# Two-layer recurrent kernel on hand-written semaphores: PSUM layout of the layer-0 gates

A Trainium2 kernel in raw Bass, reviewed for correctness before it was run.

## The reference

~~~python
import numpy as np
import jax
import jax.numpy as jnp
def _softmax(x, axis=-1):
    return jax.nn.softmax(x, axis=axis)
def _gelu(x):
    return jax.nn.gelu(x, approximate=True)
def _silu(x):
    return jax.nn.silu(x)
def _sigmoid(x):
    return jax.nn.sigmoid(x)
def _layernorm(x, axis=-1, eps=1e-05):
    m = jnp.mean(x, axis=axis, keepdims=True)
    v = jnp.var(x, axis=axis, keepdims=True)
    return (x - m) / jnp.sqrt(v + eps)
def _scatter_add(tgt, idx, src, axis=0):
    return tgt.at[idx].add(src)
def _segment_sum(src, seg, n):
    return jax.ops.segment_sum(src, seg, n)
kernel_name = 'mk_cond_resid_d2_seqx_r8_c2f0b0'
def setup_inputs(seed: int=0):
    np.random.seed(seed)
    _w = jnp.asarray
    def _rec_inputs():
        import jax
        import jax.numpy as jnp
        _rk = jax.random.key(seed)
        x = -0.000125 + 0.9999 * jax.random.normal(jax.random.fold_in(_rk, 1), (32, 128, 128), jnp.float32)
        _lenS = 128 - jax.random.randint(jax.random.fold_in(_rk, 7), (32,), 0, max(1, 128 // 4) + 1, jnp.int32)
        _lenS2 = 128 - jax.random.randint(jax.random.fold_in(_rk, 8), (32,), 0, max(1, 128 // 4) + 1, jnp.int32)
        cond_1024 = -0.00493535 + 1.00056 * jax.random.normal(jax.random.fold_in(_rk, 11), (32, 128), jnp.float32)
        return (x, cond_1024)
    x, cond_1024 = _rec_inputs()
    def _L0_cond_setup():
        import jax, jax.numpy as jnp
        import numpy as np
        import math
        N, T, D, H = (64, 64, 128, 128)
        key = jax.random.key(seed)
        k1, k2, k3, k4 = jax.random.split(key, 4)
        x = jax.random.normal(k1, (N, T, D), dtype=jnp.float32)
        h0 = jax.random.normal(k2, (N, H), dtype=jnp.float32)
        Wx = jax.random.normal(k3, (D, 4 * H), dtype=jnp.float32) / math.sqrt(D)
        Wh = jax.random.normal(k4, (H, 4 * H), dtype=jnp.float32) / math.sqrt(H)
        b = jnp.zeros((4 * H,), dtype=jnp.float32)
        return {'x': x, 'h0': h0, 'Wx': Wx, 'Wh': Wh, 'b': b}
    _L0_cond_all = _L0_cond_setup()
    _L0_cond_in = {k: v for k, v in _L0_cond_all.items() if k in ('Wx', 'Wh', 'b')}
    del _L0_cond_all
    def _L1_cond_setup():
        import jax, jax.numpy as jnp
        from jax import lax
        import numpy as np
        B, T, U = (64, 64, 128)
        key = jax.random.key(seed)
        k1, k2, k3 = jax.random.split(key, 3)
        x = jax.random.normal(k1, (B, T, U), dtype=jnp.float32)
        h0 = jax.random.normal(k2, (B, U), dtype=jnp.float32)
        limit = float(np.sqrt(6.0 / (2 * U + 2 * U)))
        weight = jax.random.uniform(k3, (2 * U, 2 * U), minval=-limit, maxval=limit, dtype=jnp.float32)
        bias = jnp.zeros((2 * U,), dtype=jnp.float32)
        return {'x': x, 'h0': h0, 'weight': weight, 'bias': bias}
    _L1_cond_all = _L1_cond_setup()
    _L1_cond_in = {k: v for k, v in _L1_cond_all.items() if k in ('weight', 'bias')}
    del _L1_cond_all
    return {'x': x, 'cond_1024': cond_1024, 'L0_cond_Wx': _L0_cond_in['Wx'], 'L0_cond_Wh': _L0_cond_in['Wh'], 'L0_cond_b': _L0_cond_in['b'], 'L1_cond_weight': _L1_cond_in['weight'], 'L1_cond_bias': _L1_cond_in['bias']}
def reference(x, cond_1024, L0_cond_Wx, L0_cond_Wh, L0_cond_b, L1_cond_weight, L1_cond_bias):
    import jax
    import jax.numpy as jnp
    def _L0_cond_ref(x, h0, Wx, Wh, b):
        import jax, jax.numpy as jnp
        import numpy as np
        import math
        N, T, D, H = (64, 64, 128, 128)
        Hdim = h0.shape[1]
        xW = jnp.einsum('ntd,dg->ntg', x, Wx) + b
        def step(carry, xw_t):
            prev_h, prev_c = carry
            a = xw_t + prev_h @ Wh
            i = jax.nn.sigmoid(a[:, :Hdim])
            f = jax.nn.sigmoid(a[:, Hdim:2 * Hdim])
            o = jax.nn.sigmoid(a[:, 2 * Hdim:3 * Hdim])
            g = jnp.tanh(a[:, 3 * Hdim:])
            next_c = f * prev_c + i * g
            next_h = o * jnp.tanh(next_c)
            return ((next_h, next_c), next_h)
        c0 = jnp.zeros_like(h0)
        _, hs = jax.lax.scan(step, (h0, c0), jnp.swapaxes(xW, 0, 1))
        return jnp.swapaxes(hs, 0, 1)
    def _L1_cond_ref(x, h0, weight, bias):
        import jax, jax.numpy as jnp
        from jax import lax
        import numpy as np
        B, T, U = (64, 64, 128)
        units = h0.shape[-1]
        def step(h, xt):
            cell_inputs = jnp.concatenate([xt, h], axis=-1)
            m = cell_inputs @ weight + bias
            g_act = m[:, :units]
            c_act = m[:, units:]
            c = jnp.tanh(c_act)
            g = jax.nn.sigmoid(g_act + 1.0)
            h_new = g * h + (1.0 - g) * c
            return (h_new, h_new)
        xs = jnp.swapaxes(x, 0, 1)
        _, ys = lax.scan(step, h0, xs)
        return jnp.swapaxes(ys, 0, 1)
    x = x + _L0_cond_ref(x, cond_1024, L0_cond_Wx, L0_cond_Wh, L0_cond_b)
    x = x + _L1_cond_ref(x, cond_1024, L1_cond_weight, L1_cond_bias)
    return x
_drawn_inputs = setup_inputs
def setup_inputs(seed=0):
    import zlib
    import numpy as np
    out = dict(_drawn_inputs(seed))
    spreads = {'L0_cond_b': (0.0, 0.1), 'L1_cond_bias': (0.0, 0.1)}
    factors = {}
    for name, (base, spread) in spreads.items():
        noise = np.random.default_rng([zlib.crc32(name.encode()), seed]).standard_normal(out[name].shape)
        drawn = base * np.exp(spread * noise) if base else spread * noise
        out[name] = jnp.asarray(drawn.astype(out[name].dtype))
    for name, factor in factors.items():
        out[name] = (out[name] * factor).astype(out[name].dtype)
    return out
~~~

## The kernel before

This version failed with a data race:

~~~text
PsumBankConflict: PSUM bank conflict (core 0): Activation READ(a0_0) and the earlier PE WRITE(a0_0) both use PSUM bank 0, partitions 0-31, and nothing orders them: the earlier instruction is PE instruction #11 and engine Activation is only synchronized with PE instructions through #10. Two engines may not access one 2048-byte PSUM bank within the same 32-partition quadrant at the same time, reads included and whether or not their bytes overlap (here partitions 0-127 on PE and 0-127 on Activation): the bank is one single-ported RAM per partition and the hardware does not arbitrate. On trn2 the NEFF runs to completion and NRT reports TRAINIUM_NC_ERROR_TYPE_PSUM_COLLISION (NRT_EXEC_COMPLETED_WITH_ERR, code 1004), a colliding read can return corrupted data and a colliding Activation or DVE write is mostly dropped; measured for every pairing of a PE write, an Activation read or write and a DVE read or write in one block, clean across quadrants and across banks. Order the two with a semaphore wait, or put them on different banks. (neuron-cc's scheduler fences such pairs, in a pass concourse does not run; Tile serializes the accesses to each PSUM bank.)
Prior Instruction I-247 :  PE Matmult out=[dt.float32@a0_0_set:[[512, 128], [1, 32]]] in=[dt.float32@hT_set+224:[[256, 128], [1, 32]], dt.float32@wh_s_set:[[512, 128], [1, 128]]] start_tensor_calc=False stop_tensor_calc=True tile_size=(128, 128) tile_position=(0, 0)  update:S[o_summed]++1
[cut]
~~~

~~~python
import concourse.bass as bass
from concourse import mybir
from contextlib import ExitStack
F32 = mybir.dt.float32
BF16 = mybir.dt.bfloat16
ALU = mybir.AluOpType
ACT = mybir.ActivationFunctionType
P = 128
N = 32
T = 128
GS = 4
GROUPS = T // GS
BODY = 2 * GS
LAG = GS
GATES = ("o", "i", "f", "g")
SOURCE = {"i": 0, "f": 1, "o": 2, "g": 3}
NG = len(GATES)
def two_layer_recurrence(nc, x, h_first, wx, wh, b0, w1, b1, out):
    x_g = x.rearrange("n (g t) d -> g t n d", t=GS)
    out_g = out.rearrange("n (g t) d -> g t n d", t=GS)
    ctx = ExitStack()
    with ctx:
        def sb(name, shape, dt=F32):
            return ctx.enter_context(nc.sbuf_tensor(name, shape, dt))
        def bank(name):
            return ctx.enter_context(nc.psum_tensor(name, [P, 512], F32))
        def sem(name):
            return ctx.enter_context(nc.semaphore(name))
        x_rows = sb("x_rows", [P, 2, P])
        cond_rows = sb("cond_rows", [N, P])
        wx_raw = sb("wx_raw", [P, NG * P])
        wh_raw = sb("wh_raw", [P, NG * P])
        w1_raw = sb("w1_raw", [P, 2, 2 * P])
        bias_rows = sb("bias_rows", [P, P])
        wx_s = sb("wx_s", [P, NG, P])
        wh_s = sb("wh_s", [P, NG, P])
        w1_s = sb("w1_s", [P, 2, 2, P])
        rest_mid = sb("rest_mid", [P, P])
        rest_low = sb("rest_low", [P, P])
        part = sb("part", [P, 3, P], BF16)
        bias_lhs = sb("bias_lhs", [P, P], BF16)
        pick_sum = sb("pick_sum", [P, 6])
        pick = sb("pick", [P, 6], BF16)
        ident = sb("ident", [P, P])
        xT = sb("xT", [P, 2, GS, N])
        x1T = sb("x1T", [P, 2, GS, N])
        hT = sb("hT", [P, BODY, N])
        uT = sb("uT", [P, BODY, N])
        sumT = sb("sumT", [P, GS, N])
        acts = sb("acts", [P, 2, (NG + 1) * N])
        pair = sb("pair", [P, 2 * N])
        tanh_c = sb("tanh_c", [P, 2, N])
        acts1 = sb("acts1", [P, 2, 2 * N])
        diff = sb("diff", [P, N])
        gated = sb("gated", [P, N])
        out_rows = sb("out_rows", [P, 2, P])
        a0 = [bank(f"a0_{i}") for i in range(2)]
        a1 = [bank(f"a1_{i}") for i in range(2)]
        xT_ps = bank("xT_ps")
        out_ps = bank("out_ps")
        x_in = [sem(f"x_in{i}") for i in range(2)]
        cond_in = sem("cond_in")
        wx_in, wh_in, w1_in, b_in = sem("wx_in"), sem("wh_in"), sem("w1_in"), sem("b_in")
        out_stored = [sem(f"out_stored{i}") for i in range(2)]
        ident_zero, ident_ready = sem("ident_zero"), sem("ident_ready")
        rows_zero = sem("rows_zero")
        wx_ready, wh_ready, w1_ready = sem("wx_ready"), sem("wh_ready"), sem("w1_ready")
        bias_step, bias_ready = sem("bias_step"), sem("bias_ready")
        cond_turned = sem("cond_turned")
        ifg_summed, o_summed = sem("ifg_summed"), sem("o_summed")
        ifg_ready, o_ready = sem("ifg_ready"), sem("o_ready")
        pair_ready, cell_ready, tanh_c_ready = sem("pair_ready"), sem("cell_ready"), sem("tanh_c_ready")
        h_ready = sem("h_ready")
        a1_summed, acts1_ready = sem("a1_summed"), sem("acts1_ready")
        diff_ready, gated_ready = sem("diff_ready"), sem("gated_ready")
        u_ready = sem("u_ready")
        x_turned, xT_ready, x1_ready = sem("x_turned"), sem("xT_ready"), sem("x1_ready")
        sum_ready, out_turned, out_ready = sem("sum_ready"), sem("out_turned"), sem("out_ready")
        block = ctx.enter_context(nc.Block())
        def a0_step(j):
            o = (j % GS) * NG * N
            return a0[j // GS % 2][:, o:o + NG * N]
        def a1_step(j):
            o = (j % GS) * 2 * N
            return a1[j // GS % 2][:, o:o + 2 * N]
        def schedule(eng, body):
            body(0, True, False)
            with eng.Fori(BODY, T - BODY, BODY) as s0:
                body(s0, False, False)
            body(T - BODY, False, True)
        @block.gpsimd
        def _(pool):
            nc.gpsimd.memset(bias_rows[:, :], 0.0).then_inc(ident_zero, 1)
            nc.gpsimd.memset(ident[:, :], 0.0).then_inc(ident_zero, 1)
            pool.wait_ge(ident_zero, 2)
            nc.gpsimd.affine_select(out=ident[:, :], in_=ident[:, :], compare_op=ALU.not_equal, fill=1.0,
                                    base=0, pattern=[[-1, P]], channel_multiplier=1).then_inc(ident_ready, 1)
            nc.gpsimd.affine_select(out=bias_rows[:, :], in_=bias_rows[:, :], compare_op=ALU.not_equal,
                                    fill=1.0, base=-6, pattern=[[0, P]],
                                    channel_multiplier=1).then_inc(rows_zero, 1)
        @block.sync
        def _(sp):
            def load_x(g, slot):
                for t in range(GS):
                    sp.dma_start(x_rows[t * N:(t + 1) * N, slot, :], x_g[g, t]).then_inc(x_in[slot], 16)
            def store_out(g, slot):
                for t in range(GS):
                    sp.dma_start(out_g[g, t], out_rows[t * N:(t + 1) * N, slot, :]).then_inc(out_stored[slot], 16)
            load_x(0, 0)
            sp.dma_start(wx_raw[:, :], wx).then_inc(wx_in, 16)
            sp.dma_start(w1_raw[:, :, :], w1.rearrange("(h k) n -> k h n", h=2)).then_inc(w1_in, 16)
            load_x(1, 1)
            def body(s0, first, last):
                g0 = s0 // GS if isinstance(s0, int) else s0 // GS
                for c in range(2):
                    s = s0 + c * GS
                    if not (last):
                        sp.wait_ge(x_turned, s + 2 * GS)
                        load_x(g0 + c + 3, (c + 1) % 2) if not (last) else None
                    if not first:
                        sp.wait_ge(out_ready, s - GS)
                        store_out(g0 + c - 2, c)
            body(0, True, False)
            with sp.Fori(BODY, T - 2 * BODY, BODY) as s0:
                body(s0, False, False)
            for s in range(T - 2 * BODY, T, GS):
                g = s // GS
                if g + 3 < GROUPS:
                    sp.wait_ge(x_turned, s + 2 * GS)
                    load_x(g + 3, (g + 1) % 2)
                sp.wait_ge(out_ready, s - GS)
                store_out(g - 2, g % 2)
            for g in range(GROUPS, GROUPS + 2):
                sp.wait_ge(out_ready, GS * (g - 1))
                store_out(g - 2, g % 2)
            for c in range(2):
                sp.wait_ge(out_stored[c], 16 * GS * GROUPS // 2)
        @block.tensor
        def _(pe):
            def turn_x(slot):
                nc.tensor.transpose(xT_ps[:, 0:P], x_rows[:, slot, :], ident[:, :]).then_inc(x_turned, GS)
            def bias0(c):
                nc.tensor.matmul(a0[c][:, :].rearrange("p (t g n) -> p t g n", t=GS, g=NG), bias_lhs[:, :],
                                 pick[:, 0:NG].unsqueeze(1).unsqueeze(3).to_broadcast([P, GS, NG, N]),
                                 start=True, stop=False, skip_group_check=True)
            def project0(c, q):
                nc.tensor.matmul(a0[c][:, :].rearrange("p (t g n) -> p t g n", t=GS, g=NG)[:, :, q, :],
                                 wx_s[:, q, :], xT[:, c, :, :], start=False, stop=False, skip_group_check=True)
            def bias1(c):
                nc.tensor.matmul(a1[c][:, 0:GS * 2 * N].rearrange("p (t g n) -> p t g n", t=GS, g=2),
                                 bias_lhs[:, :],
                                 pick[:, NG:NG + 2].unsqueeze(1).unsqueeze(3).to_broadcast([P, GS, 2, N]),
                                 start=True, stop=False, skip_group_check=True)
            def project1(c, q):
                nc.tensor.matmul(a1[c][:, 0:GS * 2 * N].rearrange("p (t g n) -> p t g n", t=GS, g=2)[:, :, q, :],
                                 w1_s[:, 0, q, :], x1T[:, c, :, :], start=False, stop=False,
                                 skip_group_check=True)
            def layer0(s, j):
                pe.wait_ge(h_ready, s + 1)
                for q in (1, 2, 3, 0):
                    mm = nc.tensor.matmul(a0_step(j)[:, q * N:(q + 1) * N], wh_s[:, q, :],
                                          hT[:, (j - 1) % BODY, :], start=False, stop=True,
                                          skip_group_check=True)
                    if q == 3:
                        mm.then_inc(ifg_summed, 1)
                mm.then_inc(o_summed, 1)
            def layer1(r, j):
                pe.wait_ge(u_ready, r + 1)
                for q in range(2):
                    mm = nc.tensor.matmul(a1_step(j)[:, q * N:(q + 1) * N], w1_s[:, 1, q, :],
                                          uT[:, (j - 1) % BODY, :], start=False, stop=True,
                                          skip_group_check=True)
                mm.then_inc(a1_summed, 1)
            def start_layer1_group(r, c):
                pe.wait_ge(x1_ready, r + GS)
                bias1(c)
                project1(c, 0)
                project1(c, 1)
            pe.wait_ge(ident_ready, 1)
            pe.wait_ge(cond_in, 16)
            nc.tensor.transpose(out_ps[:, 0:N], cond_rows[:, :], ident[0:N, 0:N]).then_inc(cond_turned, 1)
            pe.wait_ge(x_in[0], 16 * GS)
            turn_x(0)
            pe.wait_ge(bias_ready, 1)
            bias0(0)
            pe.wait_ge(wx_ready, 1)
            pe.wait_ge(xT_ready, GS)
            for q in range(NG):
                project0(0, q)
            pe.wait_ge(wh_ready, 1)
            def body(s0, first, last):
                for j in range(BODY):
                    s, c, k = s0 + j, j // GS, j % GS
                    other = (c + 1) % 2
                    more = not (last and c == 1)
                    layer0(s, j)
                    if k == 0 and more:
                        pe.wait_ge(x_in[other], 16 * GS // BODY * (s0 + (1 if c else 0) * BODY + BODY) if c else
                                   16 * GS // BODY * (s0 + BODY))
                        turn_x(other)
                    if k == 0 and not (first and c == 0):
                        if first:
                            pe.wait_ge(w1_ready, 1)
                        start_layer1_group(s - LAG, other)
                    if not (first and c == 0):
                        layer1(s - LAG, (j - LAG) % BODY)
                    if k == 1 and more:
                        bias0(other)
                        pe.wait_ge(xT_ready, s - 1 + 2 * GS)
                        project0(other, 0)
                        project0(other, 1)
                    if k == 2:
                        if not first:
                            pe.wait_ge(sum_ready, s - 2 - GS)
                            nc.tensor.transpose(out_ps[:, 0:P], sumT[:, :, :].rearrange("p t n -> p (t n)"),
                                                ident[:, :]).then_inc(out_turned, GS)
                        if more:
                            project0(other, 2)
                    if k == 3 and more:
                        project0(other, 3)
            schedule(pe, body)
            start_layer1_group(T - LAG, 1)
            for k in range(GS):
                layer1(T - LAG + k, GS + k)
            for g in range(GROUPS, GROUPS + 2):
                pe.wait_ge(sum_ready, GS * (g - 1))
                if g > GROUPS:
                    pe.wait_ge(out_ready, GS * (g - 2))
                nc.tensor.transpose(out_ps[:, 0:P], sumT[:, :, :].rearrange("p t n -> p (t n)"),
                                    ident[:, :]).then_inc(out_turned, GS)
        @block.scalar
        def _(act):
            def copy_xT(c, count):
                act.wait_ge(x_turned, count)
                nc.scalar.activation(xT[:, c, :, :].rearrange("p t n -> p (t n)"), xT_ps[:, 0:P],
                                     ACT.Copy).then_inc(xT_ready, GS)
            def copy_out(c, count, stored):
                act.wait_ge(out_turned, count)
                if stored is not None:
                    act.wait_ge(out_stored[c], stored)
                nc.scalar.activation(out_rows[:, c, :], out_ps[:, 0:P], ACT.Copy).then_inc(out_ready, GS)
            def layer0(s, j):
                act.wait_ge(ifg_summed, s + 1)
                nc.scalar.activation(acts[:, j % 2, N:NG * N], a0_step(j)[:, N:NG * N],
                                     ACT.Tanh).then_inc(ifg_ready, 1)
                act.wait_ge(o_summed, s + 1)
                nc.scalar.activation(acts[:, j % 2, 0:N], a0_step(j)[:, 0:N], ACT.Tanh).then_inc(o_ready, 1)
                act.wait_ge(cell_ready, s + 1)
                nc.scalar.activation(tanh_c[:, j % 2, :], acts[:, (j + 1) % 2, NG * N:(NG + 1) * N], ACT.Tanh,
                                     scale=0.5).then_inc(tanh_c_ready, 1)
            def layer1(r, j):
                act.wait_ge(a1_summed, r + 1)
                nc.scalar.activation(acts1[:, j % 2, :], a1_step(j), ACT.Tanh).then_inc(acts1_ready, 1)
            act.dma_start(cond_rows[:, :], h_first).then_inc(cond_in, 16)
            act.dma_start(wh_raw[:, :], wh).then_inc(wh_in, 16)
            act.wait_ge(rows_zero, 1)
            b0_v = b0.rearrange("(g n) -> g n", n=P)
            b1_v = b1.rearrange("(g n) -> g n", n=P)
            for q in range(3):
                r = 32 * q
                act.dma_start(bias_rows[r:r + 1, :], b0_v[2:3, :]).then_inc(b_in, 16)
                act.dma_start(bias_rows[r + 1:r + 3, :], b0_v[0:2, :]).then_inc(b_in, 16)
                act.dma_start(bias_rows[r + 3:r + 4, :], b0_v[3:4, :]).then_inc(b_in, 16)
                act.dma_start(bias_rows[r + 4:r + 6, :], b1_v[:, :]).then_inc(b_in, 16)
            copy_xT(0, GS)
            def body(s0, first, last):
                for j in range(BODY):
                    s, c, k = s0 + j, j // GS, j % GS
                    layer0(s, j)
                    if not (first and c == 0):
                        layer1(s - LAG, (j - LAG) % BODY)
                    if k == 0 and not (last and c == 1):
                        copy_xT((c + 1) % 2, s + 2 * GS)
                    if k == 3 and not first:
                        copy_out(c, s - 3 - GS, 16 * GS // BODY * (s0 - BODY))
            body(0, True, False)
            body1 = lambda: None
            for j in range(BODY):
                s, c, k = BODY + j, j // GS, j % GS
                layer0(s, j)
                layer1(s - LAG, (j - LAG) % BODY)
                if k == 0:
                    copy_xT((c + 1) % 2, s + 2 * GS)
                if k == 3:
                    copy_out(c, s - 3 - GS, None)
            with act.Fori(2 * BODY, T - BODY, BODY) as s0:
                body(s0, False, False)
            body(T - BODY, False, True)
            for k in range(GS):
                layer1(T - LAG + k, GS + k)
            for g in range(GROUPS, GROUPS + 2):
                copy_out(g % 2, GS * (g - 1), 16 * GS * (g // 2 - 1))
        @block.vector
        def _(dve):
            steps = [0]
            def then(ins):
                steps[0] += 1
                ins.then_inc(bias_step, 1)
                dve.wait_ge(bias_step, steps[0])
            def layer0(s, j):
                b, nxt = j % 2, (j + 1) % 2
                dve.wait_ge(ifg_ready, s + 1)
                nc.vector.scalar_tensor_tensor(out=pair[:, :], in0=acts[:, b, N:3 * N], scalar=1.0,
                                               in1=acts[:, b, 3 * N:5 * N], op0=ALU.add,
                                               op1=ALU.mult).then_inc(pair_ready, 1)
                dve.wait_ge(pair_ready, s + 1)
                nc.vector.scalar_tensor_tensor(out=acts[:, nxt, NG * N:(NG + 1) * N], in0=pair[:, N:2 * N],
                                               scalar=0.5, in1=pair[:, 0:N], op0=ALU.mult,
                                               op1=ALU.add).then_inc(cell_ready, 1)
                dve.wait_ge(o_ready, s + 1)
                dve.wait_ge(tanh_c_ready, s + 1)
                nc.vector.scalar_tensor_tensor(out=hT[:, j, :], in0=acts[:, b, 0:N], scalar=1.0,
                                               in1=tanh_c[:, b, :], op0=ALU.add,
                                               op1=ALU.mult).then_inc(h_ready, 1)
            def layer1(r, j):
                b = j % 2
                dve.wait_ge(acts1_ready, r + 1)
                nc.vector.tensor_tensor(diff[:, :], uT[:, (j - 1) % BODY, :], acts1[:, b, N:2 * N],
                                        ALU.subtract).then_inc(diff_ready, 1)
                dve.wait_ge(diff_ready, r + 1)
                nc.vector.scalar_tensor_tensor(out=gated[:, :], in0=acts1[:, b, 0:N], scalar=1.0,
                                               in1=diff[:, :], op0=ALU.add, op1=ALU.mult).then_inc(gated_ready, 1)
                dve.wait_ge(gated_ready, r + 1)
                nc.vector.scalar_tensor_tensor(out=uT[:, j, :], in0=gated[:, :], scalar=0.5,
                                               in1=acts1[:, b, N:2 * N], op0=ALU.mult,
                                               op1=ALU.add).then_inc(u_ready, 1)
            def add_layer0(c, count):
                dve.wait_ge(h_ready, count + 1)
                nc.vector.scalar_tensor_tensor(out=x1T[:, c, :, :].rearrange("p t n -> p (t n)"),
                                               in0=hT[:, c * GS:(c + 1) * GS, :].rearrange("p t n -> p (t n)"),
                                               scalar=0.5, in1=xT[:, c, :, :].rearrange("p t n -> p (t n)"),
                                               op0=ALU.mult, op1=ALU.add).then_inc(x1_ready, GS)
            def add_layer1(c, count):
                dve.wait_ge(u_ready, count + 1)
                nc.vector.tensor_tensor(sumT[:, :, :].rearrange("p t n -> p (t n)"),
                                        uT[:, c * GS:(c + 1) * GS, :].rearrange("p t n -> p (t n)"),
                                        x1T[:, c, :, :].rearrange("p t n -> p (t n)"),
                                        ALU.add).then_inc(sum_ready, GS)
            nc.vector.memset(acts[:, 0, NG * N:(NG + 1) * N], 0.0)
            dve.wait_ge(rows_zero, 1)
            dve.wait_ge(b_in, 16 * 12)
            then(nc.vector.tensor_copy(part[:, 0, :], bias_rows[:, :]))
            then(nc.vector.tensor_tensor(rest_mid[:, :], bias_rows[:, :], part[:, 0, :], ALU.subtract))
            then(nc.vector.tensor_copy(part[:, 1, :], rest_mid[:, :]))
            then(nc.vector.tensor_tensor(rest_low[:, :], rest_mid[:, :], part[:, 1, :], ALU.subtract))
            then(nc.vector.tensor_copy(part[:, 2, :], rest_low[:, :]))
            then(nc.vector.memset(bias_lhs[:, :], 0.0))
            for q in range(3):
                r = 32 * q
                then(nc.vector.tensor_copy(bias_lhs[r:r + 32, :], part[r:r + 32, q, :]))
            dve.wait_ge(ident_ready, 1)
            then(nc.vector.tensor_tensor(pick_sum[:, :], ident[:, 0:6], ident[:, 32:38], ALU.add))
            then(nc.vector.tensor_tensor(pick_sum[:, :], pick_sum[:, :], ident[:, 64:70], ALU.add))
            then(nc.vector.tensor_tensor(pick_sum[:, 4:5], pick_sum[:, 4:5], ident[:, 6:7], ALU.add))
            then(nc.vector.tensor_copy(pick[:, :], pick_sum[:, :]))
            then(nc.vector.tensor_scalar(pick[:, 0:3], pick_sum[:, 0:3], 0.5, None, ALU.mult))
            nc.vector.tensor_scalar(pick[:, 4:5], pick_sum[:, 4:5], 0.5, None, ALU.mult).then_inc(bias_ready, 1)
            dve.wait_ge(cond_turned, 1)
            nc.vector.tensor_scalar(hT[:, BODY - 1, :], out_ps[:, 0:N], 2.0, None, ALU.mult).then_inc(h_ready, 1)
            nc.vector.tensor_copy(uT[:, BODY - 1, :], out_ps[:, 0:N]).then_inc(u_ready, 1)
            dve.wait_ge(wx_in, 16)
            for q, name in enumerate(GATES):
                src = SOURCE[name] * P
                ins = nc.vector.tensor_scalar(wx_s[:, q, :], wx_raw[:, src:src + P],
                                              1.0 if name == "g" else 0.5, None, ALU.mult)
            ins.then_inc(wx_ready, 1)
            dve.wait_ge(wh_in, 16)
            for q, name in enumerate(GATES):
                src = SOURCE[name] * P
                ins = nc.vector.tensor_scalar(wh_s[:, q, :], wh_raw[:, src:src + P],
                                              0.5 if name == "g" else 0.25, None, ALU.mult)
            ins.then_inc(wh_ready, 1)
            dve.wait_ge(w1_in, 16)
            nc.vector.tensor_scalar(w1_s[:, :, 0, :], w1_raw[:, :, 0:P], 0.5, None, ALU.mult)
            nc.vector.tensor_copy(w1_s[:, :, 1, :], w1_raw[:, :, P:2 * P]).then_inc(w1_ready, 1)
            def body(s0, first, last):
                for j in range(BODY):
                    s, c, k = s0 + j, j // GS, j % GS
                    layer0(s, j)
                    if not (first and c == 0):
                        layer1(s - LAG, (j - LAG) % BODY)
                    if k == 0 and not first:
                        add_layer1(c, s - GS)
                    if k == 3:
                        dve.wait_ge(xT_ready, s + 1)
                        add_layer0(c, s + 1)
            schedule(dve, body)
            for k in range(GS):
                layer1(T - LAG + k, GS + k)
                if k == 0:
                    add_layer1(0, T - GS)
            dve.wait_ge(out_turned, T - GS)
            add_layer1(1, T)
_INS = ["x", "cond_1024", "L0_cond_Wx", "L0_cond_Wh", "L0_cond_b", "L1_cond_weight", "L1_cond_bias"]
def kernel(**inputs):
    import numpy as _np
    import concourse.bacc as _bacc
    from concourse import mybir as _mybir
    from concourse.bass_utils import run_bass_kernel_spmd as _run
    nc = _bacc.Bacc("TRN2", target_bir_lowering=False, num_devices=1)
    arrays, args = {}, []
    for name in _INS:
        a = _np.ascontiguousarray(inputs[name])
        arrays[f"in_{name}_dram"] = a
        args.append(nc.dram_tensor(f"in_{name}_dram", a.shape, _mybir.dt.from_np(a.dtype), kind="ExternalInput").ap())
    shape = inputs["x"].shape
    out = nc.dram_tensor("out_0_dram", shape, F32, kind="ExternalOutput").ap()
    two_layer_recurrence(nc, *args, out)
    r = _run(nc, [arrays], core_ids=[0])
    return r.results[0]["out_0_dram"]
~~~

## The change

The kernel runs an LSTM layer and a gated recurrent layer over 128 steps with features on partitions. Layer 1 trails layer 0 by four steps, and five engine programs are ordered only by semaphores. The change moves the output gate's pre-activations out of the shared layer-0 bank into two banks of their own, `ao`. ScalarE can then take tanh of the i, f and g gates while TensorE is still adding the output gate. Bias, input projection, recurrent matmul and the activation reads are re-indexed to match.

~~~diff
--- before.py
+++ after.py
@@ -54,8 +54,9 @@
         diff = sb("diff", [P, N])
         gated = sb("gated", [P, N])
         out_rows = sb("out_rows", [P, 2, P])
         a0 = [bank(f"a0_{i}") for i in range(2)]
+        ao = [bank(f"ao_{i}") for i in range(2)]
         a1 = [bank(f"a1_{i}") for i in range(2)]
         xT_ps = bank("xT_ps")
         out_ps = bank("out_ps")
         x_in = [sem(f"x_in{i}") for i in range(2)]
@@ -76,11 +77,18 @@
         u_ready = sem("u_ready")
         x_turned, xT_ready, x1_ready = sem("x_turned"), sem("xT_ready"), sem("x1_ready")
         sum_ready, out_turned, out_ready = sem("sum_ready"), sem("out_turned"), sem("out_ready")
         block = ctx.enter_context(nc.Block())
+        def a0_group(c):
+            return a0[c][:, 0:GS * 3 * N].rearrange("p (t g n) -> p t g n", t=GS, g=3)
+        def ao_group(c):
+            return ao[c][:, 0:GS * N].rearrange("p (t n) -> p t n", t=GS)
         def a0_step(j):
-            o = (j % GS) * NG * N
-            return a0[j // GS % 2][:, o:o + NG * N]
+            o = (j % GS) * 3 * N
+            return a0[j // GS % 2][:, o:o + 3 * N]
+        def ao_step(j):
+            o = (j % GS) * N
+            return ao[j // GS % 2][:, o:o + N]
         def a1_step(j):
             o = (j % GS) * 2 * N
             return a1[j // GS % 2][:, o:o + 2 * N]
         def schedule(eng, body):
@@ -139,13 +147,16 @@
         def _(pe):
             def turn_x(slot):
                 nc.tensor.transpose(xT_ps[:, 0:P], x_rows[:, slot, :], ident[:, :]).then_inc(x_turned, GS)
             def bias0(c):
-                nc.tensor.matmul(a0[c][:, :].rearrange("p (t g n) -> p t g n", t=GS, g=NG), bias_lhs[:, :],
-                                 pick[:, 0:NG].unsqueeze(1).unsqueeze(3).to_broadcast([P, GS, NG, N]),
+                nc.tensor.matmul(a0_group(c), bias_lhs[:, :],
+                                 pick[:, 1:NG].unsqueeze(1).unsqueeze(3).to_broadcast([P, GS, 3, N]),
+                                 start=True, stop=False, skip_group_check=True)
+                nc.tensor.matmul(ao_group(c), bias_lhs[:, :],
+                                 pick[:, 0:1].unsqueeze(1).to_broadcast([P, GS, N]),
                                  start=True, stop=False, skip_group_check=True)
             def project0(c, q):
-                nc.tensor.matmul(a0[c][:, :].rearrange("p (t g n) -> p t g n", t=GS, g=NG)[:, :, q, :],
+                nc.tensor.matmul(a0_group(c)[:, :, q - 1, :] if q else ao_group(c),
                                  wx_s[:, q, :], xT[:, c, :, :], start=False, stop=False, skip_group_check=True)
             def bias1(c):
                 nc.tensor.matmul(a1[c][:, 0:GS * 2 * N].rearrange("p (t g n) -> p t g n", t=GS, g=2),
                                  bias_lhs[:, :],
@@ -157,9 +168,9 @@
                                  skip_group_check=True)
             def layer0(s, j):
                 pe.wait_ge(h_ready, s + 1)
                 for q in (1, 2, 3, 0):
-                    mm = nc.tensor.matmul(a0_step(j)[:, q * N:(q + 1) * N], wh_s[:, q, :],
+                    mm = nc.tensor.matmul(a0_step(j)[:, (q - 1) * N:q * N] if q else ao_step(j), wh_s[:, q, :],
                                           hT[:, (j - 1) % BODY, :], start=False, stop=True,
                                           skip_group_check=True)
                     if q == 3:
                         mm.then_inc(ifg_summed, 1)
@@ -240,12 +251,12 @@
                     act.wait_ge(out_stored[c], stored)
                 nc.scalar.activation(out_rows[:, c, :], out_ps[:, 0:P], ACT.Copy).then_inc(out_ready, GS)
             def layer0(s, j):
                 act.wait_ge(ifg_summed, s + 1)
-                nc.scalar.activation(acts[:, j % 2, N:NG * N], a0_step(j)[:, N:NG * N],
+                nc.scalar.activation(acts[:, j % 2, N:NG * N], a0_step(j),
                                      ACT.Tanh).then_inc(ifg_ready, 1)
                 act.wait_ge(o_summed, s + 1)
-                nc.scalar.activation(acts[:, j % 2, 0:N], a0_step(j)[:, 0:N], ACT.Tanh).then_inc(o_ready, 1)
+                nc.scalar.activation(acts[:, j % 2, 0:N], ao_step(j), ACT.Tanh).then_inc(o_ready, 1)
                 act.wait_ge(cell_ready, s + 1)
                 nc.scalar.activation(tanh_c[:, j % 2, :], acts[:, (j + 1) % 2, NG * N:(NG + 1) * N], ACT.Tanh,
                                      scale=0.5).then_inc(tanh_c_ready, 1)
             def layer1(r, j):
~~~

## The check

The check is the build for the chip, then a run in the instruction-level simulator with its race detector on. The run must end, and the outputs must be finite and agree with the reference within bounds. The ways it can end:

A. it passes
B. a data race: two accesses to the same memory (SBUF, PSUM or DRAM) that nothing orders, a PSUM bank conflict among them
C. a semaphore race: a wait that different increments can meet, or an increment or clear that is not ordered with a wait and can change what the wait sees
D. deadlock or hang: instructions wait on each other for ever, whether the build finds the cycle, the simulator stops, or the run times out
E. NaN or inf turns up in an output or on the way
F. wrong values: finite, but they differ from the reference by more than the check allows
G. a read of memory that was never written or still holds another tile's data, or an access out of bounds
H. the build refuses the kernel: no space, an operand or instruction that the hardware rules do not allow, or a check of the builder such as low-precision accumulation
I. the chip stops the program with an error

## The review, before the run

**The changed PSUM area.** The banks are `a0`×2, `ao`×2, `a1`×2, `xT_ps` and `out_ps`. That makes eight of 2 KiB, exactly what the PSUM page of the Trainium skill gives per partition.

The old conflict is closed. ScalarE reads `a0_step(j)` after `ifg_summed`, while the matmul still in flight writes `ao_step(j)`, another bank. The next write to either bank waits `pe.wait_ge(h_ready, s + 1)`. That follows VectorE's waits on `o_ready` and `tanh_c_ready`, and so both ScalarE reads.

`bias0(other)` at k == 1 writes banks whose last read was in the previous group, already covered by `h_ready`.

Accumulation is sound. Each bank gets one `start=True` bias matmul covering all the columns later used (384 in `a0`, 128 in `ao`). Every later matmul has `start=False`.

**Indices.** Gates q = 1, 2, 3 sit at `(q - 1) * N`, and the 96 columns land in `acts[:, j % 2, N:NG * N]` as i, f, g. `pick[:, 1:NG]` and `pick[:, 0:1]` broadcast to [P,4,3,32] and [P,4,32], matching the outputs. Safe.

**Numerics.** `hT` holds 2h and the cell slot holds 2c. The 0.25/0.5 weight scales, `scale=0.5` on the cell tanh and the halved bias picks agree with this. The row of ones at partition 6 supplies the `+ 1.0` of the layer-1 gate. Safe.

**Other buffers in the first steps.**
- `xT_ps`: TensorE waits `xT_ready` before the next turn. Safe.
- `acts`, `pair`, `tanh_c`: each reuse is behind `h_ready` or `cell_ready`. Safe.
- Bias rows: twelve DMAs against `16 * 12`, issued after `rows_zero`. Safe.

**Input loads against `x_in`: the place that deserves least trust.** Each `load_x` adds 4 × 16 = 64 to `x_in[slot]`. SyncE loads the following groups:
- Before the loop: `load_x(0, 0)` and `load_x(1, 1)`.
- `body(0, True, False)`: `load_x(g0 + c + 3, (c + 1) % 2)`, which gives group 3 to slot 1 and group 4 to slot 0.
- `Fori(BODY, T - 2 * BODY, BODY)`, s0 = 8…104: groups 5 to 30.
- Tail: only `g = 28` passes `g + 3 < GROUPS`, giving group 31.

Group 2 is in none of these. The steady state loads group g+3 once group g+1 has been turned. The prologue therefore needed a third load into slot 0 after `x_turned` reached 4, and no line issues it.

Follow the counts:
1. TensorE turns group 0, so `x_turned` = 4 and `x_in[0]` = 64.
2. At step 0 it waits `x_in[1] >= 8 * 8 = 64`, which is met, and turns group 1. `x_turned` = 8.
3. SyncE passes `sp.wait_ge(x_turned, s + 2 * GS)` with 8 and loads group 3 into slot 1. It then waits for 12 before loading group 4 into slot 0.
4. At step 4 (c = 1, k = 0) TensorE runs `layer0(4, 4)`. It then waits `16 * GS // BODY * (s0 + BODY + BODY)` = 8 × 16 = 128 on `x_in[0]`, which stands at 64.

The next source of `x_in[0]` is the group 4 load, which waits for the turn TensorE has not made; the loop's loads into slot 0 stand behind it on SyncE. The two wait on each other.

ScalarE finishes step 4 of layer 0 and stops on `a1_summed >= 1`. VectorE stops on `acts1_ready >= 1`. GpSimd has finished. Nothing can move.

The previous version died at TensorE instruction #11, in step 0, so its run never reached step 4.

**Does anything fail earlier?** Up to step 4 no `a1` matmul, output transpose or store has run. `a0[1]` and `ao[1]` are on their first use. `x_rows` slot 1 is overwritten only after `x_turned` = 8. All operands read are initialised: the cell memset, the initial `hT`, and `pick`. The earlier build accepted the same loops and waits, and the new operands are ordinary slices and broadcasts. No earlier race or uninitialised read was found.

Chances: A 2%, B 3%, C 1%, D 91%, E 0.5%, F 0.5%, G 0.5%, H 1%, I 0.5%.

Forecast: D

## The result

The version deadlocked.

~~~text
DeadlockException: Deadlock detected!
simulate(): machine quiescent with 11 timeline(s) still parked — deadlock:
  core 0 I-1000: parked on DeviceAcquire { device: Engine { engine: DVE, component: WAIT_STAGE }, role: OTHER, parts: DeviceParts { mask: 65535, mode: 0 } }
  core 0 I-1002: parked on DeviceAcquire { device: Engine { engine: DVE, component: WAIT_STAGE }, role: OTHER, parts: DeviceParts { mask: 65535, mode: 0 } }
  core 0 I-1004: parked on DeviceAcquire { device: Engine { engine: DVE, component: WAIT_STAGE }, role: OTHER, parts: DeviceParts { mask: 65535, mode: 0 } }
  core 0 I-1006: parked on DeviceAcquire { device: Engine { engine: DVE, component: WAIT_STAGE }, role: OTHER, parts: DeviceParts { mask: 65535, mode: 0 } }
  core 0 I-1345: parked on SemWait { wait: SyncWait { sync_type: semaphore, id: 96, ant_name: Some("barrier_Pool_Activation_PE_DVE_SP_gather"), wait_mode: sem_ge_imm, wait_value: Some(4), wait_reg: None }, receive_overhead_ns: 8 }
  core 0 I-278: parked on SemWait { wait: SyncWait { sync_type: semaphore, id: 100, ant_name: Some("x_in0"), wait_mode: sem_ge_imm, wait_value: Some(128), wait_reg: None }, receive_overhead_ns: 12 }
  core 0 I-610: parked on SemWait { wait: SyncWait { sync_type: semaphore, id: 126, ant_name: Some("a1_summed"), wait_mode: sem_ge_imm, wait_value: Some(1), wait_reg: None }, receive_overhead_ns: 8 }
  core 0 I-611: parked on DeviceAcquire { device: Engine { engine: Activation, component: WAIT_STAGE }, role: OTHER, parts: DeviceParts { mask: 65535, mode: 0 } }
  core 0 I-79: parked on SemWait { wait: SyncWait { sync_type: semaphore, id: 131, ant_name: Some("x_turned"), wait_mode: sem_ge_imm, wait_value: Some(12), wait_reg: None }, receive_overhead_ns: 0 }
  core 0 I-996: parked on SemWait { wait: SyncWait { sync_type: semaphore, id: 127, ant_name: Some("acts1_ready"), wait_mode: sem_ge_imm, wait_value: Some(1), wait_reg: None }, receive_overhead_ns: 7 }
  core 0 I-998: parked on DeviceAcquire { device: Engine { engine: DVE, component: WAIT_STAGE }, role: OTHER, parts: DeviceParts { mask: 65535, mode: 0 } }
  Core 0: PE waits for SP, SP waits for PE.
  The program has branches, so an instruction said to be still to come may never run.
  Core 0: PE is stuck at I-278 (EventSemaphore, just before kernel.py:149): x_in0 (Sem100) is 64 and must be >= 128. SP I-79 (DMACopy, kernel.py:113) would add 16, but SP is stuck at it; 7 more instructions would add to it.
[cut]
~~~

## The repair

A later version passed the same check. Against the failing version:

~~~diff
--- before.py
+++ after.py
@@ -118,6 +118,8 @@
             sp.dma_start(wx_raw[:, :], wx).then_inc(wx_in, 16)
             sp.dma_start(w1_raw[:, :, :], w1.rearrange("(h k) n -> k h n", h=2)).then_inc(w1_in, 16)
             load_x(1, 1)
+            sp.wait_ge(x_turned, GS)
+            load_x(2, 0)
             def body(s0, first, last):
                 g0 = s0 // GS if isinstance(s0, int) else s0 // GS
                 for c in range(2):
~~~

## Why

**The fault.** The input loads never bring in group 2. SyncE fills the two slots of `x_rows`, and each `load_x` adds 4 × 16 = 64 to `x_in[slot]`. Before `body(0, True, False)` its only `load_x` calls are `load_x(0, 0)` and `load_x(1, 1)`. After that it issues `load_x(g0 + c + 3, (c + 1) % 2)`, which starts at group 3. The steady state runs three groups ahead, while the prologue covers only two.

**Code order on TensorE, the first waiter.**
1. The prologue turns group 0, so `x_turned` is 4.
2. Step 0 waits for `x_in[1]` at 64 and turns group 1, so `x_turned` is 8.
3. Step 4 (c = 1, k = 0) waits on `x_in[0]` for `16 * GS // BODY * (s0 + (1 if c else 0) * BODY + BODY)`, which is 8 × 16 = 128. Only after that would it turn a third group and bring `x_turned` to 12.

**Code order on SyncE, the holder.**
1. Group 0 goes to slot 0, so `x_in[0]` is 64. Group 1 goes to slot 1.
2. In `body(0, True, False)` with c = 0, `sp.wait_ge(x_turned, s + 2 * GS)` asks for 8 and is met. Group 3 goes to slot 1.
3. With c = 1 the same line asks for 4 + 8 = 12. Only after that would group 4 go to slot 0.

TensorE therefore waits for an increment that stands behind SyncE's wait. SyncE waits for the turn that stands behind TensorE's wait.

The message says the same: `x_in0 (Sem100) is 64 and must be >= 128`, and SP's I-79 is parked on `x_turned` with value 12. A constant 128 on `x_in[0]` occurs only at step 4, and a constant 12 on SyncE only at c = 1 of the first body, because the looped bodies compute their values from `s0`. The tool's "7 more instructions" also fits: three DMAs remain of group 4's load, and the loop body has four for slot 0.

The other stops follow from this. ScalarE is parked on `a1_summed` for 1, because TensorE stopped before its first `layer1`. VectorE is parked on `acts1_ready` for 1.

**Relation to the change.** The `ao` banks have no part in the hang; the diff touches no SyncE line and no `x_in` wait. The earlier version had the same loads but stopped in step 0. Its PE instruction #11 is the eleventh transpose or matmul: two transposes, one bias, four projections, then gates 1, 2, 3 and 0 of step 0. The `hT_set+224` operand, which is slot 7, agrees. The bank conflict hid the missing load.

**The repair.** `load_x(2, 0)` raises `x_in[0]` to 128. TensorE can then turn group 2, `x_turned` reaches 12, and SyncE goes on. The line before it, `sp.wait_ge(x_turned, GS)`, orders the overwrite of slot 0 behind the turn of group 0, which reads it. TensorE reaches that turn without any SyncE instruction after `load_x(1, 1)`, so the new wait adds no cycle.

Both lines are a cure. They supply the missing data and bring slot 0 to 16 loads, the even groups 0 to 30. Lowering TensorE's wait to 64 instead would have let it turn group 0's rows again as group 2; not run.

**Not settled.** The failing run shows nothing past step 4. The later version passed, and it differs from this one only by these two lines, so the remaining layout and waits stood up to the check.

## On a chip

The chip would hang as well, because both waits are ordinary semaphore waits, and every instruction that would satisfy one stands behind the other. This rests on the code, and on the Trainium skill's "Debugging Trainium Hangs", which counts an unsatisfiable set of semaphore waits among the causes of a hang and says that such an execute is reported as a timeout or as status 1204; no chip run is shown.

## The review in hindsight

The review named the fault, the engines and the counts, and the run and the repair bear them out. What decided it was listing the groups loaded by every SyncE phase with real numbers: 0 and 1 before the loop, 3 and 4 in the first body, 5 to 30 in the `Fori`, 31 in the tail. The gap at group 2 showed at once.

It then carried the gap into semaphore values, 64 against 128 on `x_in[0]` and 8 against 12 on `x_turned`, and checked that the next source of `x_in[0]` stood behind TensorE's own missing turn. That closed the cycle, rather than leaving it at a missing load that might have shown up as wrong values.

It looked beyond the edited lines and noted that the previous version had died in step 0, so that run said nothing about step 4. It also described the needed load "into slot 0 after `x_turned` reached 4", which is what the repair does. The run shows no real flaw in it.

## What to carry to other kernels

When a loop prefetches several groups ahead, list every group that the prologue, the loop and the tail load, and check that each occurs once. Then set the total increments of each slot's semaphore against the consumer's first few waits.

A run that stopped early has proved nothing about later steps. After a fix to the first error, trace the untouched code past the point where the old run stopped.
